# A change to a kernel

A Trainium2 kernel in raw Bass. Each change is traced through the code before it is run; then its result is given, and at the end why.

## The inputs

From the reference program:

~~~python
kernel_name = 'mk_perceiver_d1_seqx_r8_c9bd00'
~~~

The reference program's inputs, by name, type and shape:

~~~text
x: float32 [16, 32, 512]
ctx_4096: float32 [16, 512, 512]
L0_xattn_Wq: float32 [512, 512]
L0_xattn_Wk: float32 [512, 128]
L0_xattn_Wv: float32 [512, 128]
L0_xattn_Wo: float32 [512, 512]
L0_attn_Wq: float32 [512, 512]
L0_attn_Wk: float32 [512, 128]
L0_attn_Wv: float32 [512, 128]
L0_attn_Wo: float32 [512, 512]
L0_ffn_weight_q3: int8 [8192, 12]
L0_ffn_weight_norm: float32 [8192, 1]
L0_ffn_bias: float32 [512]
~~~

## The kernel

This version passes the check below. Parts that the changes do not touch are left out, as marked.

~~~python
from contextlib import ExitStack
import numpy as np
import concourse.bass as bass
from concourse import mybir
from concourse.alu_op_type import AluOpType as ALU
F32 = mybir.dt.float32
F32R = mybir.dt.float32r
BF16 = mybir.dt.bfloat16
I32 = mybir.dt.int32
U8 = mybir.dt.uint8
ACT = mybir.ActivationFunctionType
AX = mybir.AxisListType.X
P = 128
B, S, D, KEYS = 16, 32, 512, 512
HEADS, G, HD = 32, 8, 16
R = HEADS // G
KV = G * HD
C = D // P
KT = KEYS // P
TOK = B * S
TILES = TOK // P
BPT = P // S
GS = 32
SCALE = float(HD) ** -0.5
EPS = 1e-5
MASKED = -1e30
NGRP = D * TILES // GS
NTRIP = NGRP * GS // 8
CHUNKED = ("residual1", "queries", "keys_values")
STEPS = [(step, c) for step in ("residual1", "normalise1", "transpose1", "queries", "keys_values", "heads_to_columns",
# ... lines 31 to 33 left out
SPLIT_AT = {(14, 1): 0, (14, 2): 1, (14, 4): 2, (14, 5): 3, (14, 6): 4, (14, 7): 5}
EARLY = {(14, 3): [(0, 0)], (14, 5): [(1, 0)], (14, 7): [(2, 0)], (15, 0): [(3, 0), (4, 0)],
# ... lines 36 to 40 left out
LATE = [(0, 3), (1, 3), (2, 3), (3, 3), (6, 2), (7, 2), (8, 2), (4, 3), (9, 2), (10, 2), (5, 3), (11, 2), (12, 2),
# ... lines 42 to 45 left out
K_PART = (0, 0, 0, 1, 1, 2)
Q_PART = (0, 1, 2, 0, 1, 0)
SLOTS = len(K_PART)
STACK = SLOTS * HD
HALF = G // 2
MROWS = 3 * HALF
ROWS = STACK + MROWS
VW = HD + 1
TILE = 32
def constants():
# ... lines 56 to 59 left out
    rope = np.tile(rope, (P // S, 1, 1)).astype(np.float32)
# ... lines 61 to 71 left out
def perceiver(nc, x_d, ctx_d, xwq_d, xwk_d, xwv_d, xwo_d, swq_d, swk_d, swv_d, swo_d, q3_d, norm_d, bias_d,
# ... lines 73 to 75 left out
    with ExitStack() as ctx:
        def sb(name, shape, dt=F32):
            return ctx.enter_context(nc.sbuf_tensor(name, shape, dt))
        def sem(name):
            return ctx.enter_context(nc.semaphore(name))
        ident = sb("ident_sb", [P, P])
        ident_h = sb("ident_h", [P, P], BF16)
# ... lines 83 to 91 left out
        cx = sb("cx", [P, 2, KT, D])
        cT_h = sb("cT_h", [P, C, KEYS], F32R)
        cT_l = sb("cT_l", [P, C, KEYS], F32R)
        kparts = sb("kparts", [P, 2, 3, KEYS], BF16)
        kres = sb("kres", [P, KEYS])
        vT = sb("vT", [P, KEYS])
# ... lines 98 to 100 left out
        zeros = sb("zeros", [P, KEYS], BF16)
        negmax = sb("negmax", [P, 2, G])
        maxres = sb("maxres", [P, 2, HALF])
        mparts = sb("mparts", [P, 2, 3, HALF], BF16)
        rden = sb("rden", [P, 2, G])
        o_raw = sb("o_raw", [P, 2, P])
        o_sb = sb("o_sb", [P, 2, G, HD])
        oT = sb("oT", [P, TILES, R, P])
# ... lines 109 to 159 left out
        def bank(name):
            return ctx.enter_context(nc.psum_tensor(name, [P, 512], F32))
        b_t = bank("b_t")
        b_x = bank("b_x")
        b_k = bank("b_k")
        b_v = bank("b_v")
        b_s = bank("b_s")
        b_c = [bank(f"b_c{i}") for i in range(2)]
        b_d = bank("b_d")
        b_y = (b_t, b_s)
        bank_x, bank_y = (b_k, b_t, b_c[0], b_x), (b_v, b_s, b_c[1], b_d)
        names = """wkv_loaded consts_loaded ident_loaded x_loaded xwq_loaded sel_loaded packed_loaded
            wkv_high wkv_split identh_ready ones_ready ctx_transposed ctx_high ctx_low k_summed v_chunk k_high k_res
            k_mid k_low vT_ready v_transposed v_ready s_ready max_ready mpart_high mpart_res mpart_mid mpart_ready
            m_transposed mrows_ready st_ready exp_ready pv_ready oraw_ready oraw_transposed rden_ready o_ready o_transposed oT_ready
            ln1_step ln1_var ln1_std xh_ready xh_transposed xhT_ready q_summed q_high q_res q_mid q_low
            wq_ordered zeros_ready unpack_step unpacked w_scaled w_step w_ready w_transposed wT_high wT_ready swq_high swq_ready swkv_high swkv_ready pv_zero weights_loaded swkv_loaded swq_loaded tail_weights_loaded
            wo_summed x1_ready xn_transposed xnT_high xnT_ready
            sq_summed sq_turned q_rot_ready skv_summed sk_turned v2_ready k_rot_ready q_transposed q2T_ready spread_ready
            v_spread vbd_ready k_transposed k2T_ready kbd_ready ss_summed smax_ready ss_shifted p2_ready ssum_ready rsum_ready
# ... lines 180 to 182 left out
        (wkv_loaded, consts_loaded, ident_loaded, x_loaded, xwq_loaded, sel_loaded, packed_loaded,
         wkv_high, wkv_split, identh_ready, ones_ready, ctx_transposed, ctx_high, ctx_low, k_summed, v_chunk, k_high, k_res,
         k_mid, k_low, vT_ready, v_transposed, v_ready, s_ready, max_ready, mpart_high, mpart_res, mpart_mid, mpart_ready,
         m_transposed, mrows_ready, st_ready, exp_ready, pv_ready, oraw_ready, oraw_transposed, rden_ready, o_ready, o_transposed, oT_ready,
         ln1_step, ln1_var, ln1_std, xh_ready, xh_transposed, xhT_ready, q_summed, q_high, q_res, q_mid, q_low,
         wq_ordered, zeros_ready, unpack_step, unpacked, w_scaled, w_step, w_ready, w_transposed, wT_high, wT_ready, swq_high, swq_ready, swkv_high, swkv_ready, pv_zero, weights_loaded, swkv_loaded, swq_loaded, tail_weights_loaded,
         wo_summed, x1_ready, xn_transposed, xnT_high, xnT_ready,
         sq_summed, sq_turned, q_rot_ready, skv_summed, sk_turned, v2_ready, k_rot_ready, q_transposed, q2T_ready, spread_ready,
         v_spread, vbd_ready, k_transposed, k2T_ready, kbd_ready, ss_summed, smax_ready, ss_shifted, p2_ready, ssum_ready, rsum_ready,
# ... lines 192 to 195 left out
        ctx_loaded = [sem(f"ctx_loaded{i}") for i in range(2)]
        kstack_loaded = [sem(f"kstack_loaded{i}") for i in range(4)]
        qstack_loaded = [sem(f"qstack_loaded{i}") for i in range(4)]
        FIRST, LAST, TRIPS = -2, B + 1, 3
        def slots(eng, slot, start, after=None):
            for n in range(FIRST, start):
                slot(n, 0)
                if after is not None:
                    after(n)
            with eng.Fori(0, TRIPS) as trip:
                for n in range(start, start + 4):
                    slot(n, trip)
            for n in range(start + 4 * TRIPS, LAST + 1):
                slot(n, 0)
        def looped(trip):
            return not isinstance(trip, int)
        def live(m, trip):
            return looped(trip) or 0 <= m < B
        def wait(eng, semaphore, per, m, extra, trip):
            base = per * m + extra
            if looped(trip):
                assert base >= 0
                eng.wait_ge(semaphore, 4 * per * trip + base)
            elif base > 0:
                eng.wait_ge(semaphore, base)
        def wait_ring(eng, semaphores, m, trip, dmas=1):
            ring = len(semaphores)
            base = 16 * dmas * (m // ring + 1)
            if looped(trip):
                eng.wait_ge(semaphores[m % ring], 16 * dmas * (4 // ring) * trip + base)
            elif m >= 0:
                eng.wait_ge(semaphores[m % ring], base)
        def splits_keys(n, g, trip):
            if not looped(trip) and (n, g) in ((-1, 7), (0, 0)):
                return g == 7
            return g == 0 and live(n + 1, trip)
        def count(eng, semaphore, value):
            if value > 0:
                eng.wait_ge(semaphore, value)
# ... lines 235 to 242 left out
        def early(n, g, steps):
            for number, t in EARLY.get((n, g), ()):
                take(number, t, steps)
        def late(steps):
            for number, t in LATE:
                take(number, t, steps)
        block = ctx.enter_context(nc.Block())
        @block.sync
        def _(sp):
            def load_ctx(m, trip):
                sp.dma_start(cx[:, m % 2], ctx_d[4 * trip + m].rearrange("(p a) d -> p a d", a=KT)).then_inc(ctx_loaded[m % 2], 16)
            def stack_keys(m, part):
                for s in range(SLOTS):
                    if K_PART[s] == part:
                        sp.dma_start(kstack[HD * s:HD * s + HD, m % 4], kparts[:, m % 2, part]).then_inc(kstack_loaded[m % 4], 16)
# ... lines 258 to 274 left out
            def slot(n, trip):
                if not looped(trip):
                    load_weights(n)
                m = n + 1
                if looped(trip):
                    through, passed, transposed, split = (
                        sp.snap(step * trip + base) for step, base in
                        ((4 * G, max(1, G * (n - 2))), (4 * G, G * (n - 1)), (4 * C, C * m + C), (4, m + 1)))
                else:
                    through, passed, transposed, split = max(1, G * (n - 2)), G * (n - 1), C * m + C, m + 1
                if live(m, trip):
                    if looped(trip) or n >= 1:
                        sp.wait_ge(st_ready, through)
                    if not looped(trip) and m in (2, 3):
                        sp.wait_ge(unpacked, 1)
                    for part, done in enumerate((k_high, k_mid, k_low)):
                        sp.wait_ge(done, split)
                        stack_keys(m, part)
                        if part == 1 and live(n + 3, trip):
                            sp.wait_ge(ctx_transposed, transposed)
                            load_ctx(n + 3, trip)
                if live(n + 2, trip) and (looped(trip) or n >= 0):
                    if looped(trip) or n > 1:
                        sp.wait_ge(st_ready, passed)
                    stack_queries(n + 2, trip)
# ... lines 300 to 324 left out
        @block.gpsimd
        def _(pool):
            nc.gpsimd.memset(vaug[:, :, :, :, HD:VW], 1.0).then_inc(ones_ready, 1)
            nc.gpsimd.memset(zeros[:], 0.0).then_inc(zeros_ready, 1)
            pool.wait_ge(zeros_ready, 1)
            def key_parts(m, trip):
                wait(pool, k_res, 1, m, 1, trip)
                wait_ring(pool, kstack_loaded, m - 2, trip, SLOTS)
# ... lines 333 to 346 left out
            def slot(n, trip):
                if live(n - 1, trip):
                    max_parts(n - 1, 1, trip)
                if splits_keys(n, 0, trip):
                    key_parts(n + 1, trip)
                if live(n, trip):
                    max_parts(n, 0, trip)
                for g in range(G):
                    early(n, g, steps)
# ... lines 356 to 394 left out
        def _(act):
# ... lines 396 to 402 left out
            def key_high(m, trip):
                wait(act, k_summed, 1, m, 1, trip)
                wait_ring(act, kstack_loaded, m - 2, trip, SLOTS)
                nc.scalar.activation(kparts[:, m % 2, 0], b_k[:], ACT.Copy).then_inc(k_high, 1)
            def max_rows(m, half, trip):
                wait(act, m_transposed, 2, m, half + 1, trip)
                nc.scalar.activation(qstack[STACK:ROWS, m % 4, HALF * half:HALF * half + HALF],
                                     b_x[STACK:ROWS, 0:P // 2].bitcast(BF16).unsqueeze(1).to_broadcast([MROWS, HALF, P]),
                                     ACT.Copy).then_inc(mrows_ready, 1)
            def slot(n, trip):
                for g in range(G):
                    if splits_keys(n, g, trip):
                        key_high(n + 1 + g // 7, trip)
                    if g == 1 and live(n + 1, trip):
                        m = n + 1
                        wait(act, v_chunk, C, m, C, trip)
                        wait(act, v_transposed, 1, m, 0, trip)
                        nc.scalar.activation(vT[:], b_v[:], ACT.Copy).then_inc(vT_ready, 1)
                    if g % 2 == 0 and live(n + 2, trip):
                        m, c = n + 2, g // 2
                        wait(act, ctx_transposed, C, m, c + 1, trip)
                        wait(act, v_chunk, C, m - 1, c + 1, trip)
                        nc.scalar.activation(cT_h[:, c], b_t[:], ACT.Copy).then_inc(ctx_high, 1)
                        if not looped(trip):
                            head(n, g)
                    if g == 2 and live(n - 1, trip):
                        max_rows(n - 1, 1, trip)
                    if live(n - 1, trip):
                        m = n - 1
                        wait(act, st_ready, G, m, g + 1, trip)
                        wait(act, pv_ready, 2, m - 1, g // HALF + 1, trip)
                        nc.scalar.activation(pT[:, g], b_c[g % 2][:].rearrange("p (a n) -> p a n", a=KT),
                                             ACT.Exp, scale=SCALE).then_inc(exp_ready, 1)
                    if g == 2 and live(n - 2, trip):
                        m = n - 2
                        wait(act, pv_ready, 2, m, 2, trip)
                        wait(act, oraw_transposed, 1, m, 0, trip)
                        nc.scalar.activation(o_raw[:], b_d[:, 0:2 * P].rearrange("p (h n) -> p h n", h=2), ACT.Copy).then_inc(oraw_ready, 1)
                    if g == 7 and live(n, trip):
                        max_rows(n, 0, trip)
                    if (n, g) == (-1, 7):
                        for c in range(C):
                            act.wait_ge(w_transposed, c + 1)
                            nc.scalar.activation(wT_h[:, c], b_y[c % 2][:], ACT.Copy).then_inc(wT_high, 1)
                    if (n, g) in SPLIT_AT:
                        split_weights(SPLIT_AT[n, g])
                    early(n, g, steps)
# ... lines 450 to 490 left out
            def head(n, g):
                if (n, g) == (-2, 4):
                    act.wait_ge(ln1_var, 1)
                    nc.scalar.activation(rstd[:], mv[:, :, 1], ACT.Sqrt).then_inc(ln1_std, 1)
                if (n, g) == (-2, 6):
                    act.wait_ge(xwq_loaded, 16)
                    for c in (2, 3):
                        nc.scalar.activation(wq_dg[:, c].rearrange("p r (d g) -> p r d g", g=G),
                                             xwq[:, c].rearrange("p (g r d) -> p r d g", g=G, r=R), ACT.Copy).then_inc(wq_ordered, 1)
                    for t in range(TILES):
                        act.wait_ge(xh_transposed, t + 1)
                        nc.scalar.activation(xhT[:, :, P * t:P * t + P], (b_x, b_s, *b_c)[t][:].rearrange("p (c n) -> p c n", c=C),
                                             ACT.Copy).then_inc(xhT_ready, 1)
                if n == -1:
                    for r in (g // 2,):
                        act.wait_ge(q_summed, r + 1)
                        nc.scalar.activation(qparts[:, 0, :, r], b_c[r % 2][:].rearrange("p (b t) -> p b t", t=S),
                                             ACT.Copy).then_inc(q_high, 1)
                        act.wait_ge(q_res, r + 1)
                        nc.scalar.activation(qparts[:, 1, :, r], xh[:, r].rearrange("p (b t) -> p b t", t=S), ACT.Copy).then_inc(q_mid, 1)
# ... lines 511 to 519 left out
        def _(dve):
# ... lines 521 to 524 left out
                                    wkv_h[:, 0].rearrange("p c (d g) -> p c d g", g=G).bitcast(F32), ALU.subtract).then_inc(wkv_split, 1)
            nc.vector.tensor_tensor(wkv_l[:, 1], wkv_raw[:, 1], wkv_h[:, 1].bitcast(F32), ALU.subtract).then_inc(wkv_split, 1)
            def normalise(m, trip):
                acc = b_d[:, 2 * P:].rearrange("p (g v) -> p g v", v=TILE)
                wait(dve, oraw_transposed, 1, m, 1, trip)
                nc.vector.reciprocal(rden[:, m % 2], acc[:, :, HD]).then_inc(rden_ready, 1)
                wait(dve, rden_ready, 1, m, 1, trip)
                nc.vector.tensor_tensor(o_sb[:, m % 2], acc[:, :, 0:HD],
                                        rden[:, m % 2].unsqueeze(2).to_broadcast([P, G, HD]), ALU.mult).then_inc(o_ready, 1)
            def slot(n, trip):
                for g in range(G):
                    if live(n, trip):
                        wait(dve, s_ready, G, n, g + 1, trip)
                        if g % HALF == 0:
                            wait(dve, mpart_res, 2, n - 2, g // HALF + 1, trip)
                        nc.vector.tensor_reduce(negmax[:, n % 2, g:g + 1], b_s[:], AX, ALU.max, negate=True).then_inc(max_ready, 1)
                    if g == 6 and live(n - 2, trip):
                        m = n - 2
                        wait(dve, o_transposed, 1, m, 1, trip)
                        tile = m // BPT + trip
                        nc.vector.tensor_copy(oT[:, tile, :, S * (m % BPT):S * (m % BPT) + S],
                                              b_x[:, 0:P].rearrange("p (r t) -> p r t", r=R)).then_inc(oT_ready, 1)
                    if splits_keys(n, g, trip):
                        m = n + 1 + g // 7
                        wait(dve, k_high, 1, m, 1, trip)
                        wait(dve, k_low, 1, m - 1, 1, trip)
                        nc.vector.tensor_tensor(kres[:], b_k[:], kparts[:, m % 2, 0], ALU.subtract).then_inc(k_res, 1)
                    if g % 2 == 0 and live(n + 2, trip):
                        m, c = n + 2, g // 2
                        wait(dve, ctx_high, C, m, c + 1, trip)
                        nc.vector.tensor_tensor(cT_l[:, c], b_t[:], cT_h[:, c].bitcast(F32), ALU.subtract).then_inc(ctx_low, 1)
                        if not looped(trip):
                            head(n, g)
                    if g == 4 and live(n + 1, trip):
                        m = n + 1
                        wait(dve, v_transposed, 1, m, 1, trip)
                        nc.vector.tensor_copy(vaug[:, m % 4, :, :, 0:HD],
                                              b_x[:].rearrange("p (a g d) -> p a g d", a=KT, g=G)).then_inc(v_ready, 1)
                    if g == 3 and live(n - 2, trip):
                        normalise(n - 2, trip)
                    if (n, g) == (-1, 7):
                        for c in range(C):
                            dve.wait_ge(wT_high, c + 1)
                            nc.vector.tensor_tensor(wT_l[:, c], b_y[c % 2][:], wT_h[:, c].bitcast(F32), ALU.subtract).then_inc(wT_ready, 1)
                    if (n, g) in SPLIT_AT:
                        split_weights(SPLIT_AT[n, g])
                    early(n, g, steps)
            def unpack(piece):
                SHR, SHL, AND, OR = ALU.logical_shift_right, ALU.logical_shift_left, ALU.bitwise_and, ALU.bitwise_or
# ... lines 574 to 704 left out
            late(steps)
        @block.tensor
        def _(pe):
            def ctx_chunk(m, c, trip):
                if c == 0:
                    wait_ring(pe, ctx_loaded, m, trip)
                wait(pe, ctx_low, C, m, c, trip)
                for a in range(KT):
                    last = nc.tensor.transpose(b_t[:, P * a:P * a + P], cx[:, m % 2, a, P * c:P * c + P], ident[:])
                last.then_inc(ctx_transposed, 1)
            def project(m, which, c, trip):
                wait(pe, ctx_low, C, m, c + 1, trip)
                if c == 0:
                    wait(pe, vT_ready if which else k_res, 1, m, 0, trip)
                out = (b_k, b_v)[which][:]
                nc.tensor.matmul(out, wkv_h[:, which, c], cT_h[:, c], start=(c == 0), stop=False)
                nc.tensor.matmul(out, wkv_l[:, which, c], cT_h[:, c], start=False, stop=False)
                last = nc.tensor.matmul(out, wkv_h[:, which, c], cT_l[:, c], start=False, stop=(c == C - 1))
                if which == 1:
                    last.then_inc(v_chunk, 1)
                elif c == C - 1:
                    last.then_inc(k_summed, 1)
            def max_rows(m, half, trip):
                wait(pe, mpart_ready, 2, m, half + 1, trip)
                nc.tensor.transpose(b_x[STACK:ROWS, 0:P // 2].bitcast(BF16),
                                    mparts[:, half].rearrange("p k j -> p (k j)"), ident_h[:]).then_inc(m_transposed, 1)
            def times_v(m, half, trip):
                wait(pe, exp_ready, G, m, HALF * (half + 1), trip)
                if half == 0:
                    wait(pe, v_ready, 1, m, 1, trip)
                    wait(pe, o_ready, 1, m, 0, trip)
                    if not looped(trip) and m == 0:
                        pe.wait_ge(pv_zero, 1)
                for a in range(KT):
                    for j in range(HALF):
                        g = HALF * half + j
                        last = nc.tensor.matmul(b_d[TILE * j:TILE * j + VW, P * half:P * half + P], vaug[:, m % 4, a, g],
                                                pT[:, g, a], start=(a == 0), stop=(a == KT - 1))
                last.then_inc(pv_ready, 1)
            def slot(n, trip):
                for g in range(G):
# ... lines 746 to 749 left out
                        wait(pe, max_ready, G, n, g, trip)
                        nc.tensor.matmul(b_s[:], qstack[0:STACK, n % 4, g], kstack[0:STACK, n % 4, g],
                                         start=True, stop=True).then_inc(s_ready, 1)
                    if g == 0 and live(n + 2, trip):
                        ctx_chunk(n + 2, 0, trip)
                    if live(n - 1, trip):
                        m = n - 1
                        wait(pe, exp_ready, G, m, g - 1, trip)
# ... lines 758 to 767 left out
                    if g == 6 and live(n - 1, trip):
                        times_v(n - 1, 0, trip)
                    if g == 2 and live(n - 1, trip):
                        wait(pe, mrows_ready, 2, n - 1, 1, trip)
                        max_rows(n - 1, 1, trip)
                    if g == 3 and live(n + 1, trip):
                        m = n + 1
                        wait(pe, vT_ready, 1, m, 1, trip)
                        if live(n - 1, trip):
                            wait(pe, mrows_ready, 2, n - 1, 2, trip)
                        for a in range(KT):
                            last = nc.tensor.transpose(b_x[:, P * a:P * a + P], vT[:, P * a:P * a + P], ident[:])
                        last.then_inc(v_transposed, 1)
                    if g == 3 and live(n - 2, trip):
                        m = n - 2
                        wait(pe, oraw_ready, 1, m, 1, trip)
                        for half in range(2):
                            last = nc.tensor.transpose(b_d[:, P * (2 + half):P * (3 + half)], o_raw[:, half], ident[:])
                        last.then_inc(oraw_transposed, 1)
                    if not looped(trip) and n == -2 and g == 1:
                        pe.wait_ge(wkv_split, 2)
                    if g % 2 and live(n + 2, trip) and n != -1:
                        if g < 7:
                            ctx_chunk(n + 2, g // 2 + 1, trip)
                        project(n + 2, 0, g // 2, trip)
                    if g == 5 and live(n - 2, trip):
                        m = n - 2
                        if live(n + 1, trip):
                            wait(pe, v_ready, 1, n + 1, 1, trip)
                        elif live(n - 1, trip):
                            wait(pe, mrows_ready, 2, n - 1, 2, trip)
                        wait(pe, o_ready, 1, m, 1, trip)
                        nc.tensor.transpose(b_x[:, 0:P], o_sb[:, m % 2].rearrange("p g d -> p (g d)"), ident[:]).then_inc(o_transposed, 1)
                    if g == 6 and live(n, trip):
                        if live(n + 1, trip):
                            wait(pe, v_ready, 1, n + 1, 1, trip)
                        if live(n - 2, trip):
                            wait(pe, oT_ready, 1, n - 2, 1, trip)
                        if not looped(trip) and n == 0:
                            pe.wait_ge(identh_ready, 1)
                            pe.wait_ge(sel_loaded, 64)
                        max_rows(n, 0, trip)
                    if g == 0 and live(n + 1, trip):
                        project(n + 1, 1, C - 1, trip)
                    if g in (2, 4, 6) and live(n + 2, trip) and n != -1:
                        project(n + 2, 1, g // 2 - 1, trip)
                    if not looped(trip):
                        head(n, g)
                    early(n, g, steps)
# ... lines 817 to 826 left out
            def residual1(t, r):
                pe.wait_ge(oT_ready, BPT * (t + 1))
                if t == 0 and r == 0:
                    pe.wait_ge(weights_loaded, 16 * G)
                    pe.wait_ge(tail_weights_loaded, 16 * G)
                for semaphore, value in ((wT_ready, C), (wT_ready, C), (exp_ready, G * B))[t:t + 1]:
                    pe.wait_ge(semaphore, value)
                last = nc.tensor.matmul(bank_x[t][:], oT[:, t, r], wo[:, r], start=(r == 0), stop=(r == R - 1))
                if r == R - 1:
                    last.then_inc(wo_summed, 1)
            def transpose_rows(t, norm):
                pe.wait_ge(xn_ready[norm], t + 1)
                for semaphore, value in ((vT_ready, B), (max_ready, G * B), (exp_ready, G * B))[t:t + 1] if norm == 0 else ():
                    pe.wait_ge(semaphore, value)
                for c in range(C):
                    last = nc.tensor.transpose((bank_y, bank_x)[norm][t][:, P * c:P * c + P], xn[:, t, P * c:P * c + P], ident[:])
                last.then_inc((xn_transposed, xn2_transposed)[norm], 1)
# ... lines 844 to 890 left out
                                                vbd[:, t, b, KV // 2 * h:KV // 2 * (h + 1)], pT2[:, t, b, h], start=True, stop=True)
                last.then_inc(so_summed, 1)
            def residual2(t):
                pe.wait_ge(o2T_ready, t + 1)
                rows_by(lambda r: o2T[:, t, r].rearrange("p b t -> p (b t)"), lambda r: swo[:, r], R, bank_y[t][:], swo_summed)
            def feed_forward(t):
                pe.wait_ge(xnT2_ready, t + 1)
# ... lines 898 to 905 left out
                         transpose2=lambda t: transpose_rows(t, 1), feed_forward=feed_forward)
            def head(n, g):
                if (n, g) == (-2, 7):
                    for t in range(TILES):
                        pe.wait_ge(xh_ready, t + 1)
                        for c in range(C):
                            last = nc.tensor.transpose((b_x, b_s, *b_c)[t][:, P * c:P * c + P], xh[:, t, P * c:P * c + P], ident[:])
                        last.then_inc(xh_transposed, 1)
                if n == -1 and g % 2 == 0:
                    r = g // 2
                    if r > 0:
                        ctx_chunk(1, r, 0)
                    pe.wait_ge(xhT_ready, TILES)
                    pe.wait_ge(wq_ordered, C)
                    count(pe, q_res, r - 1)
                    for c in range(C):
                        last = nc.tensor.matmul(b_c[r % 2][:], wq_dg[:, c, r], xhT[:, c], start=(c == 0), stop=(c == C - 1))
                    last.then_inc(q_summed, 1)
                if (n, g) == (-1, 7):
                    for which, chunks in ((0, C), (1, C - 1)):
                        for c in range(chunks):
                            project(1, which, c, 0)
                    pe.wait_ge(w_ready, 1)
                    pe.wait_ge(ctx_low, 2 * C)
                    for c in range(C):
                        count(pe, wT_ready, c - 1)
                        for t in range(TILES):
                            at = D * t + P * c
                            last = nc.tensor.transpose(b_y[c % 2][:, P * t:P * t + P], wnat[:, at:at + P], ident[:])
                        last.then_inc(w_transposed, 1)
                    pe.wait_ge(wT_ready, C)
            pe.wait_ge(ident_loaded, 16)
            slots(pe, slot, 2)
            late(steps)
_INS = ["x", "ctx_4096", "L0_xattn_Wq", "L0_xattn_Wk", "L0_xattn_Wv", "L0_xattn_Wo", "L0_attn_Wq", "L0_attn_Wk",
        "L0_attn_Wv", "L0_attn_Wo", "L0_ffn_weight_q3", "L0_ffn_weight_norm", "L0_ffn_bias"]
def kernel(**inputs):
# ... lines 943 to 952 left out
    for name, a in arrays.items():
        feeds[f"in_{name}_dram"] = a
        args.append(nc.dram_tensor(f"in_{name}_dram", a.shape, _mybir.dt.from_np(a.dtype), kind="ExternalInput").ap())
    out = nc.dram_tensor("out_dram", (B, S, D), F32, kind="ExternalOutput").ap()
# ... lines 957 to 960 left out
~~~

## The check

Each version is built for the chip and then run in the instruction-level simulator with its race detector on. The run must end, and the outputs must be finite and agree with the reference within bounds. A version can fail by a data race, a semaphore race, a deadlock, NaN or inf, wrong values, a read of memory that it has not written, or a refusal by the build. The simulator fills memory that was never written with NaN and refuses most reads of bytes that still belong to an earlier tile.

## Change 1, to the kernel above

~~~diff
--- before.py
+++ after.py
@@ -101,7 +101,8 @@
         zeros = sb("zeros", [P, KEYS], BF16)
         negmax = sb("negmax", [P, 2, G])
         maxres = sb("maxres", [P, 2, HALF])
-        mparts = sb("mparts", [P, 2, 3, HALF], BF16)
+        mwide = sb("mwide", [P, 2, P], BF16)
+        mparts = mwide[:, :, STACK:ROWS].rearrange("p h (k j) -> p h k j", k=3)
         rden = sb("rden", [P, 2, G])
         o_raw = sb("o_raw", [P, 2, P])
         o_sb = sb("o_sb", [P, 2, G, HD])
@@ -166,14 +167,18 @@
         b_s = bank("b_s")
         b_c = [bank(f"b_c{i}") for i in range(2)]
         b_d = bank("b_d")
-        b_y = (b_t, b_s)
+        b_y = (b_x, b_s)
+        b_tx = (b_t, b_x)
+        o_rows = b_d[:, 2 * P:4 * P]
+        o_cols = b_d[:, 2 * P:3 * P]
+        m_rows = b_d[:, 3 * P:3 * P + P // 2].bitcast(BF16)
         bank_x, bank_y = (b_k, b_t, b_c[0], b_x), (b_v, b_s, b_c[1], b_d)
         names = """wkv_loaded consts_loaded ident_loaded x_loaded xwq_loaded sel_loaded packed_loaded
             wkv_high wkv_split identh_ready ones_ready ctx_transposed ctx_high ctx_low k_summed v_chunk k_high k_res
             k_mid k_low vT_ready v_transposed v_ready s_ready max_ready mpart_high mpart_res mpart_mid mpart_ready
             m_transposed mrows_ready st_ready exp_ready pv_ready oraw_ready oraw_transposed rden_ready o_ready o_transposed oT_ready
             ln1_step ln1_var ln1_std xh_ready xh_transposed xhT_ready q_summed q_high q_res q_mid q_low
-            wq_ordered zeros_ready unpack_step unpacked w_scaled w_step w_ready w_transposed wT_high wT_ready swq_high swq_ready swkv_high swkv_ready pv_zero weights_loaded swkv_loaded swq_loaded tail_weights_loaded
+            wq_ordered zeros_ready mwide_ready unpack_step unpacked w_scaled w_step w_ready w_transposed wT_high wT_ready swq_high swq_ready swkv_high swkv_ready pv_zero weights_loaded swkv_loaded swq_loaded tail_weights_loaded
             wo_summed x1_ready xn_transposed xnT_high xnT_ready
             sq_summed sq_turned q_rot_ready skv_summed sk_turned v2_ready k_rot_ready q_transposed q2T_ready spread_ready
             v_spread vbd_ready k_transposed k2T_ready kbd_ready ss_summed smax_ready ss_shifted p2_ready ssum_ready rsum_ready
@@ -185,7 +190,7 @@
          k_mid, k_low, vT_ready, v_transposed, v_ready, s_ready, max_ready, mpart_high, mpart_res, mpart_mid, mpart_ready,
          m_transposed, mrows_ready, st_ready, exp_ready, pv_ready, oraw_ready, oraw_transposed, rden_ready, o_ready, o_transposed, oT_ready,
          ln1_step, ln1_var, ln1_std, xh_ready, xh_transposed, xhT_ready, q_summed, q_high, q_res, q_mid, q_low,
-         wq_ordered, zeros_ready, unpack_step, unpacked, w_scaled, w_step, w_ready, w_transposed, wT_high, wT_ready, swq_high, swq_ready, swkv_high, swkv_ready, pv_zero, weights_loaded, swkv_loaded, swq_loaded, tail_weights_loaded,
+         wq_ordered, zeros_ready, mwide_ready, unpack_step, unpacked, w_scaled, w_step, w_ready, w_transposed, wT_high, wT_ready, swq_high, swq_ready, swkv_high, swkv_ready, pv_zero, weights_loaded, swkv_loaded, swq_loaded, tail_weights_loaded,
          wo_summed, x1_ready, xn_transposed, xnT_high, xnT_ready,
          sq_summed, sq_turned, q_rot_ready, skv_summed, sk_turned, v2_ready, k_rot_ready, q_transposed, q2T_ready, spread_ready,
          v_spread, vbd_ready, k_transposed, k2T_ready, kbd_ready, ss_summed, smax_ready, ss_shifted, p2_ready, ssum_ready, rsum_ready,
@@ -197,15 +202,15 @@
         kstack_loaded = [sem(f"kstack_loaded{i}") for i in range(4)]
         qstack_loaded = [sem(f"qstack_loaded{i}") for i in range(4)]
         FIRST, LAST, TRIPS = -2, B + 1, 3
-        def slots(eng, slot, start, after=None):
+        def slots(eng, slot, start, after=None, trips=TRIPS):
             for n in range(FIRST, start):
                 slot(n, 0)
                 if after is not None:
                     after(n)
-            with eng.Fori(0, TRIPS) as trip:
+            with eng.Fori(0, trips) as trip:
                 for n in range(start, start + 4):
                     slot(n, trip)
-            for n in range(start + 4 * TRIPS, LAST + 1):
+            for n in range(start + 4 * trips, LAST + 1):
                 slot(n, 0)
         def looped(trip):
             return not isinstance(trip, int)
@@ -282,17 +287,17 @@
                         ((4 * G, max(1, G * (n - 2))), (4 * G, G * (n - 1)), (4 * C, C * m + C), (4, m + 1)))
                 else:
                     through, passed, transposed, split = max(1, G * (n - 2)), G * (n - 1), C * m + C, m + 1
+                if live(m, trip) and (looped(trip) or n >= 1):
+                    sp.wait_ge(st_ready, through)
+                if live(n + 3, trip) and (looped(trip) or n >= -1):
+                    sp.wait_ge(ctx_transposed, transposed)
+                    load_ctx(n + 3, trip)
                 if live(m, trip):
-                    if looped(trip) or n >= 1:
-                        sp.wait_ge(st_ready, through)
                     if not looped(trip) and m in (2, 3):
                         sp.wait_ge(unpacked, 1)
                     for part, done in enumerate((k_high, k_mid, k_low)):
                         sp.wait_ge(done, split)
                         stack_keys(m, part)
-                        if part == 1 and live(n + 3, trip):
-                            sp.wait_ge(ctx_transposed, transposed)
-                            load_ctx(n + 3, trip)
                 if live(n + 2, trip) and (looped(trip) or n >= 0):
                     if looped(trip) or n > 1:
                         sp.wait_ge(st_ready, passed)
@@ -325,7 +330,9 @@
         @block.gpsimd
         def _(pool):
             nc.gpsimd.memset(vaug[:, :, :, :, HD:VW], 1.0).then_inc(ones_ready, 1)
+            nc.gpsimd.memset(mwide[:], 0.0).then_inc(mwide_ready, 1)
             nc.gpsimd.memset(zeros[:], 0.0).then_inc(zeros_ready, 1)
+            pool.wait_ge(mwide_ready, 1)
             pool.wait_ge(zeros_ready, 1)
             def key_parts(m, trip):
                 wait(pool, k_res, 1, m, 1, trip)
@@ -407,25 +414,25 @@
             def max_rows(m, half, trip):
                 wait(act, m_transposed, 2, m, half + 1, trip)
                 nc.scalar.activation(qstack[STACK:ROWS, m % 4, HALF * half:HALF * half + HALF],
-                                     b_x[STACK:ROWS, 0:P // 2].bitcast(BF16).unsqueeze(1).to_broadcast([MROWS, HALF, P]),
+                                     m_rows[STACK:ROWS].unsqueeze(1).to_broadcast([MROWS, HALF, P]),
                                      ACT.Copy).then_inc(mrows_ready, 1)
             def slot(n, trip):
                 for g in range(G):
                     if splits_keys(n, g, trip):
                         key_high(n + 1 + g // 7, trip)
-                    if g == 1 and live(n + 1, trip):
+                    if g % 2 == 0 and live(n + 2, trip):
+                        m, c = n + 2, g // 2
+                        wait(act, ctx_transposed, C, m, c + 1, trip)
+                        wait(act, v_chunk, C, m - 1, c + 1, trip)
+                        nc.scalar.activation(cT_h[:, c], b_tx[c % 2][:], ACT.Copy).then_inc(ctx_high, 1)
+                        if not looped(trip):
+                            head(n, g)
+                    if g == 2 and live(n + 1, trip):
                         m = n + 1
                         wait(act, v_chunk, C, m, C, trip)
                         wait(act, v_transposed, 1, m, 0, trip)
                         nc.scalar.activation(vT[:], b_v[:], ACT.Copy).then_inc(vT_ready, 1)
-                    if g % 2 == 0 and live(n + 2, trip):
-                        m, c = n + 2, g // 2
-                        wait(act, ctx_transposed, C, m, c + 1, trip)
-                        wait(act, v_chunk, C, m - 1, c + 1, trip)
-                        nc.scalar.activation(cT_h[:, c], b_t[:], ACT.Copy).then_inc(ctx_high, 1)
-                        if not looped(trip):
-                            head(n, g)
-                    if g == 2 and live(n - 1, trip):
+                    if g == 3 and live(n - 1, trip):
                         max_rows(n - 1, 1, trip)
                     if live(n - 1, trip):
                         m = n - 1
@@ -433,7 +440,7 @@
                         wait(act, pv_ready, 2, m - 1, g // HALF + 1, trip)
                         nc.scalar.activation(pT[:, g], b_c[g % 2][:].rearrange("p (a n) -> p a n", a=KT),
                                              ACT.Exp, scale=SCALE).then_inc(exp_ready, 1)
-                    if g == 2 and live(n - 2, trip):
+                    if g == 3 and live(n - 2, trip):
                         m = n - 2
                         wait(act, pv_ready, 2, m, 2, trip)
                         wait(act, oraw_transposed, 1, m, 0, trip)
@@ -525,7 +532,7 @@
                                     wkv_h[:, 0].rearrange("p c (d g) -> p c d g", g=G).bitcast(F32), ALU.subtract).then_inc(wkv_split, 1)
             nc.vector.tensor_tensor(wkv_l[:, 1], wkv_raw[:, 1], wkv_h[:, 1].bitcast(F32), ALU.subtract).then_inc(wkv_split, 1)
             def normalise(m, trip):
-                acc = b_d[:, 2 * P:].rearrange("p (g v) -> p g v", v=TILE)
+                acc = o_rows.rearrange("p (g v) -> p g v", v=TILE)
                 wait(dve, oraw_transposed, 1, m, 1, trip)
                 nc.vector.reciprocal(rden[:, m % 2], acc[:, :, HD]).then_inc(rden_ready, 1)
                 wait(dve, rden_ready, 1, m, 1, trip)
@@ -538,12 +545,12 @@
                         if g % HALF == 0:
                             wait(dve, mpart_res, 2, n - 2, g // HALF + 1, trip)
                         nc.vector.tensor_reduce(negmax[:, n % 2, g:g + 1], b_s[:], AX, ALU.max, negate=True).then_inc(max_ready, 1)
-                    if g == 6 and live(n - 2, trip):
+                    if g == 7 and live(n - 2, trip):
                         m = n - 2
                         wait(dve, o_transposed, 1, m, 1, trip)
                         tile = m // BPT + trip
                         nc.vector.tensor_copy(oT[:, tile, :, S * (m % BPT):S * (m % BPT) + S],
-                                              b_x[:, 0:P].rearrange("p (r t) -> p r t", r=R)).then_inc(oT_ready, 1)
+                                              o_cols.rearrange("p (r t) -> p r t", r=R)).then_inc(oT_ready, 1)
                     if splits_keys(n, g, trip):
                         m = n + 1 + g // 7
                         wait(dve, k_high, 1, m, 1, trip)
@@ -552,15 +559,15 @@
                     if g % 2 == 0 and live(n + 2, trip):
                         m, c = n + 2, g // 2
                         wait(dve, ctx_high, C, m, c + 1, trip)
-                        nc.vector.tensor_tensor(cT_l[:, c], b_t[:], cT_h[:, c].bitcast(F32), ALU.subtract).then_inc(ctx_low, 1)
+                        nc.vector.tensor_tensor(cT_l[:, c], b_tx[c % 2][:], cT_h[:, c].bitcast(F32), ALU.subtract).then_inc(ctx_low, 1)
                         if not looped(trip):
                             head(n, g)
-                    if g == 4 and live(n + 1, trip):
+                    if g == 3 and live(n + 1, trip):
                         m = n + 1
                         wait(dve, v_transposed, 1, m, 1, trip)
                         nc.vector.tensor_copy(vaug[:, m % 4, :, :, 0:HD],
-                                              b_x[:].rearrange("p (a g d) -> p a g d", a=KT, g=G)).then_inc(v_ready, 1)
-                    if g == 3 and live(n - 2, trip):
+                                              b_v[:].rearrange("p (a g d) -> p a g d", a=KT, g=G)).then_inc(v_ready, 1)
+                    if g == 4 and live(n - 2, trip):
                         normalise(n - 2, trip)
                     if (n, g) == (-1, 7):
                         for c in range(C):
@@ -705,17 +712,24 @@
             late(steps)
         @block.tensor
         def _(pe):
-            def ctx_chunk(m, c, trip):
-                if c == 0:
-                    wait_ring(pe, ctx_loaded, m, trip)
-                wait(pe, ctx_low, C, m, c, trip)
-                for a in range(KT):
-                    last = nc.tensor.transpose(b_t[:, P * a:P * a + P], cx[:, m % 2, a, P * c:P * c + P], ident[:])
-                last.then_inc(ctx_transposed, 1)
+            def ctx_part(m, c, a, trip):
+                if a == 0:
+                    if c == 0:
+                        wait_ring(pe, ctx_loaded, m, trip)
+                    wait(pe, ctx_low, C, m, c - 1, trip)
+                    if not looped(trip) and (m, c) == (1, 1):
+                        pe.wait_ge(xhT_ready, 1)
+                piece = nc.tensor.transpose(b_tx[c % 2][:, P * a:P * a + P], cx[:, m % 2, a, P * c:P * c + P], ident[:])
+                if a == KT - 1:
+                    piece.then_inc(ctx_transposed, 1)
+            def ctx_ahead(n, g, second, trip):
+                m, c = (n + 2, g // 2 + 1) if g < 6 else (n + 3, 0)
+                if live(m, trip):
+                    ctx_part(m, c, 2 * (g % 2) + second, trip)
             def project(m, which, c, trip):
                 wait(pe, ctx_low, C, m, c + 1, trip)
                 if c == 0:
-                    wait(pe, vT_ready if which else k_res, 1, m, 0, trip)
+                    wait(pe, v_ready if which else k_res, 1, m, 0, trip)
                 out = (b_k, b_v)[which][:]
                 nc.tensor.matmul(out, wkv_h[:, which, c], cT_h[:, c], start=(c == 0), stop=False)
                 nc.tensor.matmul(out, wkv_l[:, which, c], cT_h[:, c], start=False, stop=False)
@@ -726,8 +740,8 @@
                     last.then_inc(k_summed, 1)
             def max_rows(m, half, trip):
                 wait(pe, mpart_ready, 2, m, half + 1, trip)
-                nc.tensor.transpose(b_x[STACK:ROWS, 0:P // 2].bitcast(BF16),
-                                    mparts[:, half].rearrange("p k j -> p (k j)"), ident_h[:]).then_inc(m_transposed, 1)
+                wait(pe, mrows_ready, 2, m, half, trip)
+                nc.tensor.transpose(m_rows, mwide[:, half], ident_h[:]).then_inc(m_transposed, 1)
             def times_v(m, half, trip):
                 wait(pe, exp_ready, G, m, HALF * (half + 1), trip)
                 if half == 0:
@@ -750,8 +764,10 @@
                         wait(pe, max_ready, G, n, g, trip)
                         nc.tensor.matmul(b_s[:], qstack[0:STACK, n % 4, g], kstack[0:STACK, n % 4, g],
                                          start=True, stop=True).then_inc(s_ready, 1)
-                    if g == 0 and live(n + 2, trip):
-                        ctx_chunk(n + 2, 0, trip)
+                    if not looped(trip) and (n, g) == (FIRST, 0):
+                        for a in range(KT):
+                            ctx_part(0, 0, a, trip)
+                    ctx_ahead(n, g, 0, trip)
                     if live(n - 1, trip):
                         m = n - 1
                         wait(pe, exp_ready, G, m, g - 1, trip)
@@ -768,49 +784,37 @@
                     if g == 6 and live(n - 1, trip):
                         times_v(n - 1, 0, trip)
                     if g == 2 and live(n - 1, trip):
-                        wait(pe, mrows_ready, 2, n - 1, 1, trip)
                         max_rows(n - 1, 1, trip)
                     if g == 3 and live(n + 1, trip):
-                        m = n + 1
-                        wait(pe, vT_ready, 1, m, 1, trip)
+                        wait(pe, vT_ready, 1, n + 1, 1, trip)
+                        for a in range(KT):
+                            last = nc.tensor.transpose(b_v[:, P * a:P * a + P], vT[:, P * a:P * a + P], ident[:])
+                        last.then_inc(v_transposed, 1)
+                    if g == 4 and live(n - 2, trip):
+                        m = n - 2
+                        wait(pe, oraw_ready, 1, m, 1, trip)
+                        wait(pe, oT_ready, 1, m, 0, trip)
                         if live(n - 1, trip):
                             wait(pe, mrows_ready, 2, n - 1, 2, trip)
-                        for a in range(KT):
-                            last = nc.tensor.transpose(b_x[:, P * a:P * a + P], vT[:, P * a:P * a + P], ident[:])
-                        last.then_inc(v_transposed, 1)
-                    if g == 3 and live(n - 2, trip):
-                        m = n - 2
-                        wait(pe, oraw_ready, 1, m, 1, trip)
                         for half in range(2):
-                            last = nc.tensor.transpose(b_d[:, P * (2 + half):P * (3 + half)], o_raw[:, half], ident[:])
+                            last = nc.tensor.transpose(o_rows[:, P * half:P * half + P], o_raw[:, half], ident[:])
                         last.then_inc(oraw_transposed, 1)
-                    if not looped(trip) and n == -2 and g == 1:
-                        pe.wait_ge(wkv_split, 2)
-                    if g % 2 and live(n + 2, trip) and n != -1:
-                        if g < 7:
-                            ctx_chunk(n + 2, g // 2 + 1, trip)
-                        project(n + 2, 0, g // 2, trip)
-                    if g == 5 and live(n - 2, trip):
-                        m = n - 2
-                        if live(n + 1, trip):
-                            wait(pe, v_ready, 1, n + 1, 1, trip)
-                        elif live(n - 1, trip):
-                            wait(pe, mrows_ready, 2, n - 1, 2, trip)
-                        wait(pe, o_ready, 1, m, 1, trip)
-                        nc.tensor.transpose(b_x[:, 0:P], o_sb[:, m % 2].rearrange("p g d -> p (g d)"), ident[:]).then_inc(o_transposed, 1)
+                    if g == 6 and live(n - 2, trip):
+                        wait(pe, o_ready, 1, n - 2, 1, trip)
+                        nc.tensor.transpose(o_cols, o_sb[:, n % 2].rearrange("p g d -> p (g d)"), ident[:]).then_inc(o_transposed, 1)
                     if g == 6 and live(n, trip):
-                        if live(n + 1, trip):
-                            wait(pe, v_ready, 1, n + 1, 1, trip)
-                        if live(n - 2, trip):
-                            wait(pe, oT_ready, 1, n - 2, 1, trip)
                         if not looped(trip) and n == 0:
                             pe.wait_ge(identh_ready, 1)
+                            pe.wait_ge(mwide_ready, 1)
                             pe.wait_ge(sel_loaded, 64)
                         max_rows(n, 0, trip)
-                    if g == 0 and live(n + 1, trip):
-                        project(n + 1, 1, C - 1, trip)
-                    if g in (2, 4, 6) and live(n + 2, trip) and n != -1:
-                        project(n + 2, 1, g // 2 - 1, trip)
+                    if not looped(trip) and n == -2 and g == 2:
+                        pe.wait_ge(wkv_split, 2)
+                    if g < 2 and live(n + 1, trip):
+                        project(n + 1, 1, 2 + g, trip)
+                    if g >= 2 and live(n + 2, trip) and n != -1:
+                        project(n + 2, *((0, 0), (0, 1), (1, 0), (0, 2), (1, 1), (0, 3))[g - 2], trip)
+                    ctx_ahead(n, g, 1, trip)
                     if not looped(trip):
                         head(n, g)
                     early(n, g, steps)
@@ -828,7 +832,6 @@
                 pe.wait_ge(oT_ready, BPT * (t + 1))
                 if t == 0 and r == 0:
                     pe.wait_ge(weights_loaded, 16 * G)
-                    pe.wait_ge(tail_weights_loaded, 16 * G)
                 for semaphore, value in ((wT_ready, C), (wT_ready, C), (exp_ready, G * B))[t:t + 1]:
                     pe.wait_ge(semaphore, value)
                 last = nc.tensor.matmul(bank_x[t][:], oT[:, t, r], wo[:, r], start=(r == 0), stop=(r == R - 1))
@@ -836,7 +839,7 @@
                     last.then_inc(wo_summed, 1)
             def transpose_rows(t, norm):
                 pe.wait_ge(xn_ready[norm], t + 1)
-                for semaphore, value in ((vT_ready, B), (max_ready, G * B), (exp_ready, G * B))[t:t + 1] if norm == 0 else ():
+                for semaphore, value in ((v_ready, B), (max_ready, G * B), (exp_ready, G * B))[t:t + 1] if norm == 0 else ():
                     pe.wait_ge(semaphore, value)
                 for c in range(C):
                     last = nc.tensor.transpose((bank_y, bank_x)[norm][t][:, P * c:P * c + P], xn[:, t, P * c:P * c + P], ident[:])
@@ -891,6 +894,8 @@
                                                 vbd[:, t, b, KV // 2 * h:KV // 2 * (h + 1)], pT2[:, t, b, h], start=True, stop=True)
                 last.then_inc(so_summed, 1)
             def residual2(t):
+                if t == 0:
+                    pe.wait_ge(tail_weights_loaded, 16 * G)
                 pe.wait_ge(o2T_ready, t + 1)
                 rows_by(lambda r: o2T[:, t, r].rearrange("p b t -> p (b t)"), lambda r: swo[:, r], R, bank_y[t][:], swo_summed)
             def feed_forward(t):
@@ -906,6 +911,7 @@
                          transpose2=lambda t: transpose_rows(t, 1), feed_forward=feed_forward)
             def head(n, g):
                 if (n, g) == (-2, 7):
+                    pe.wait_ge(ctx_low, C)
                     for t in range(TILES):
                         pe.wait_ge(xh_ready, t + 1)
                         for c in range(C):
@@ -913,8 +919,6 @@
                         last.then_inc(xh_transposed, 1)
                 if n == -1 and g % 2 == 0:
                     r = g // 2
-                    if r > 0:
-                        ctx_chunk(1, r, 0)
                     pe.wait_ge(xhT_ready, TILES)
                     pe.wait_ge(wq_ordered, C)
                     count(pe, q_res, r - 1)
@@ -922,7 +926,7 @@
                         last = nc.tensor.matmul(b_c[r % 2][:], wq_dg[:, c, r], xhT[:, c], start=(c == 0), stop=(c == C - 1))
                     last.then_inc(q_summed, 1)
                 if (n, g) == (-1, 7):
-                    for which, chunks in ((0, C), (1, C - 1)):
+                    for which, chunks in ((0, C), (1, 2)):
                         for c in range(chunks):
                             project(1, which, c, 0)
                     pe.wait_ge(w_ready, 1)
@@ -935,7 +939,7 @@
                         last.then_inc(w_transposed, 1)
                     pe.wait_ge(wT_ready, C)
             pe.wait_ge(ident_loaded, 16)
-            slots(pe, slot, 2)
+            slots(pe, slot, 2, trips=2)
             late(steps)
 _INS = ["x", "ctx_4096", "L0_xattn_Wq", "L0_xattn_Wk", "L0_xattn_Wv", "L0_xattn_Wo", "L0_attn_Wq", "L0_attn_Wk",
         "L0_attn_Wv", "L0_attn_Wo", "L0_ffn_weight_q3", "L0_ffn_weight_norm", "L0_ffn_bias"]
~~~

### Trace

1. The diff, in order.
- `mparts` becomes columns 96..107 of a new `mwide` [128, 2, 128] BF16.
- `b_y` becomes (b_x, b_s). New names: `b_tx` = (b_t, b_x); `o_rows` = b_d columns 256..511; `o_cols` = 256..383; `m_rows` = 384..447 as BF16.
- New semaphore `mwide_ready`; `slots` gains `trips`.
- SP: `load_ctx` moves ahead of the key stacking.
- Pool: memset of `mwide`, and a wait on it.
- ACT: reads `m_rows` and `b_tx`; `vT` moves to g 2, `max_rows(n - 1, 1)` and `o_raw` to g 3.
- DVE: `oT` copy to g 7 from `o_cols`, `vaug` copy to g 3 from b_v, `normalise` to g 4.
- PE: context transposes in four pieces, alternating b_t and b_x, chunk 0 one slot ahead; V transposed into b_v; new project order; `max_rows` of 128 rows; loop of two trips.
- Tail: `tail_weights_loaded` moves to `residual2`; t = 0 of `transpose_rows` waits on `v_ready`.

2. Are the new operands legal and written? `m_rows` is 64 fp32 words = 128 bf16, the width of a 128x128 transpose with a BF16 result, unit step and word-aligned, the clean case in the Trainium skill's PSUM page. Pool clears all of `mwide` and waits `mwide_ready` before its own later work; PE waits it at n = 0. Columns outside 96..107 stay zero. The printed shapes agree: MROWS = 12. `max_parts` is left out. SBUF growth is about 488 bytes per partition.

3. Can context pieces overwrite a live bank? `ctx_part` waits `ctx_low` at 4m + c - 1. Chunk c reuses the bank of chunk c - 2, whose count is 4m + c - 1. For c = 0 this is chunk 2 of m - 1. Exact, and it also covers ACT's read, since DVE's subtraction waits `ctx_high`.

4. Does the order feed each chunk? Chunk g//2 + 1 takes two pieces in each of two g, so chunk 1 ends at g 1 and ACT takes it at g 2; chunk 3 ends at g 5 for g 6. Chunk 0 of n + 3 ends at g 7 for g 0 of the next slot. K projections 0..3 run at g 2, 3, 5, 7, each after its conversion at g 0, 2, 4, 6. V runs at g 4, 6, then g 0, 1 of the next slot. ACT's overwrite of `cT_h[:, c]` waits `v_chunk` 4(m - 1) + c + 1; V follows K for every c on PE, so both readers are done.

5. Does the context load arrive? `load_ctx(n + 3)` waits `ctx_transposed` 4(n + 2), last chunk of n + 1, posted in slot n - 1 g 5. PE asks for it in slot n g 6. At n = -1 it waits 4 and loads context 2, with no key stacking in front. The first two loads lie in lines left out. No cycle shows.

6. Could PE's loop ask for context 16? With n = 2..5 and two trips, the last is slot 9, needing context 12. Slots 10..17 are unrolled, and `live` stops at 15. ACT and DVE still need only n + 2.

7. Startup, n = -2 and -1. Chunks 0..3 of context 0 use b_t, b_x, b_t, b_x. `head(-2, 7)` waits `ctx_low` 4 before putting xh in b_x. Chunk (1, 1) waits `xhT_ready` 1, ACT's read of b_x. At (-1, 7) PE projects K chunks 0..3 and V chunks 0..1 of context 1; slot 0 adds V 2 and 3, matching four. Then `ctx_low` 8 frees b_x for the w transposes, while b_t holds (2, 0); this is why `b_y` changed. `wT_ready` 4 is awaited before chunk (2, 1). Closed.

8. V path: PE `project(n + 1, 1, 3)` at g 1, ACT `vT` at g 2, PE transposes into b_v at g 3 after `vT_ready`, DVE copies at g 3, and `project(n + 2, 1, 0)` at g 4 waits `v_ready` n + 2, met by the copy for n + 1. No byte of b_v is reused early. PE at g 3 depends only on ACT work up to g 2.

9. Sharing b_d. Does `max_rows(n - 1, 1)` at g 2 hit `o_rows`? The older `o_rows` were finished by `o_ready` in the previous slot g 6. The transposes at g 4 wait `oraw_ready`, `oT_ready` n - 2 and `mrows_ready` 2(n - 1) + 2, so both `m_rows` and `o_cols` are consumed. At g 6 `o_cols` waits `o_ready`; `m_rows` there overwrites second-half `o_rows`, already read by then. PE's `mrows_ready` 2m + half guards each reuse. ACT at g 3 does `max_rows` then `o_raw`, and PE at g 4 waits both: no cycle.

10. Bank conflicts, not just bytes: could PE's `max_rows(n, 0)` meet DVE's `oT` copy? DVE's g 7 first reduces after `s_ready` 8n + 8, which PE posts after that transpose; the TensorE page says matmuls finish in program order. So for live n it is ordered. `times_v` half 0 waits `o_ready`. Where half 1 stands is left out. DVE's `oT` and ACT's `max_rows(n, 0)` can both read b_d at g 7, disjoint bytes. The PSUM page names read against read as a collision on silicon; no printed line orders these two. In slots 16 and 17, without scores, half 1 and an `oT` copy also lack a printed order. This stays a possible fault, as no bytes overlap.

11. Do accumulation groups survive the shared bank? Each `times_v` half runs whole, one group per quadrant j, with no transpose into b_d between its matmuls. Cleared bits then hurt no open group.

12. Tail. b_v is last read by the `vaug` copy, so `v_ready` 16 is the right guard. b_x and b_d for t = 3 follow `oT_ready` 16 through the residual. b_t's last chunk is covered by PE's `ctx_low` waits. `wo` rests on `weights_loaded` and `swo` on `tail_weights_loaded`; which DMA raises which lies in `load_weights`, left out. The wait still stands before the first printed read of `swo`.

13. Weighing: byte hazards and queue orders close with exact counts. The riskiest new access is `m_rows` inside `o_rows`, closed by `wait(pe, mrows_ready, 2, n - 1, 2, trip)` and `o_ready`. The remaining doubt is same-bank access to b_d at g 7 and in the last slots, then the moved weight wait. Forecast: it passes, with a data race as the leading alternative.

Verdict before the run: it passes the check (chance of passing: 76 in 100).

### Result

The version failed with a data race.

~~~text
PsumBankConflict: PSUM bank conflict (core 0): Activation READ(b_d) and the earlier DVE READ(b_d) both use PSUM bank 7, partitions 96-127, and nothing orders them: the earlier instruction is DVE instruction #100 and engine Activation is only synchronized with DVE instructions through #97.
Prior Instruction I-1600 : DVE TensorCopy out=[dt.float32@oT_set:R[DVE_tmp_1605][[2048, 128], [128, 4], [1, 32]]] in=[dt.float32@b_d_set+256:[[512, 128], [1, 128]]]  update:S[oT_ready]++1
Current Instruction I-916 : ACT Activation wait:S[m_transposed]>=R[Activation_tmp_913] out=[dt.bfloat16@qstack_set+395264:[[4096, 12], [1, 512]]] in=[dt.bfloat16@b_d_set+99072:[[1024, 12], [0, 4], [1, 128]], 0, 1, 0] func=ActivationFunctionType.Copy  update:S[mrows_ready]++1
~~~

## Trying a fix

Step 10 found it: ACT's `max_rows(n, 0)` (I-916, waiting only `m_transposed`) and DVE's `oT` copy (I-1600, #100; ACT synchronized through #97) read bank 7 unordered. ACT needs `oT_ready`; half 1 of `times_v`, the step's other gap, needs it too.

~~~diff
--- before.py
+++ after.py
@@ -447,4 +447,5 @@
                         nc.scalar.activation(o_raw[:], b_d[:, 0:2 * P].rearrange("p (h n) -> p h n", h=2), ACT.Copy).then_inc(oraw_ready, 1)
                     if g == 7 and live(n, trip):
+                        wait(act, oT_ready, 1, n - 2, 1, trip)
                         max_rows(n, 0, trip)
                     if (n, g) == (-1, 7):
@@ -745,4 +746,6 @@
             def times_v(m, half, trip):
                 wait(pe, exp_ready, G, m, HALF * (half + 1), trip)
+                if half == 1:
+                    wait(pe, oT_ready, 1, m, 0, trip)
                 if half == 0:
                     wait(pe, v_ready, 1, m, 1, trip)
~~~

ACT waits for count n - 1, the copy for n - 2; DVE posts it after score 7, which needs nothing from ACT's later `max_rows`. Half 1 waits for count m, the preceding copy, so slots 16 and 17 are ordered too, and `pv_ready` carries that to `o_raw`. No cycle shows. The main risk is the left-out place of half 1 against ACT's reads of `m_rows`, or a hidden fault in the tail. A pass is more likely than not. Chance of passing: 74 in 100.

The patched version passed the check.

The run confirms that the race is gone and no deadlock came, though the patched version was not run on a chip. The ACT wait orders the reported pair, the other wait is for half 1 of `times_v`, and the patch keeps the packed bank; it gives up the overlap of ACT's half-0 read, and of half 1 of `times_v`, with the `oT` copy. No run tested the patch without the half-1 wait, so the need for that wait is unproven; its place in the slot is a left-out line.

## Why change 1 failed

The deciding rule is in the message and in the Trainium skill's PSUM page: two engines in one bank and quadrant collide, reads against reads included.

Before the change the copy read b_x at g 6, and PE ran `wait(pe, oT_ready, 1, n - 2, 1, trip)` before `max_rows(n, 0)`, so `m_transposed` told ACT that the copy was over.

By that page a chip is harmed whenever the reads overlap: error 1004 and mostly wrong data. Not run on a chip.

The trace in hindsight. Step 10 found the pair but left it as "a possible fault, as no bytes overlap". That assumed that bytes decide, against the page it had just cited. Step 13 then ranked it a remaining doubt, called `m_rows` inside `o_rows` the riskiest new access, and wrongly forecast a pass.

The diff showed the lost guard: it deletes PE's `oT_ready` wait before `max_rows(n, 0)` and moves the copy to g 7. Step 1 listed the move, but no step listed the deleted wait. Putting that line back at g 6 would not do, since the copy now follows a reduction that needs PE's score of g 7.

Step 10's second doubt, `times_v` half 1 against the `oT` copy in the last slots, is closed in the patched version by the new `oT_ready` wait; whether it would have been reported is not run. Step 2's growth is wrong: 512 − 48 = 464 bytes, not 488.

To carry over. When a change packs two buffers into one PSUM bank, moves an access to a bank or drops a wait, check that something orders every pair of accesses from different engines to one bank and 32-partition quadrant, reads against reads included, even where the columns are disjoint.
